# A change to a kernel

A Trainium2 kernel in raw Bass. Each change is traced through the code before it is run; then its result is given, and at the end why.

## The inputs

From the reference program:

~~~python
kernel_name = 'mk_early_fusion_d4_tok_img768_r4_f5456f'
~~~

The reference program's inputs, by name, type and shape:

~~~text
x: float32 [16, 1, 256, 256]
txt: float32 [16, 128, 192]
L0_tok_w: float32 [192, 1024]
L0_tok_b: float32 [192]
L0_attn_Wq: float32 [192, 192]
L0_attn_Wk: float32 [192, 192]
L0_attn_Wv: float32 [192, 192]
L0_ffn_router_w: float32 [8, 192]
L0_ffn_Wg: float32 [8, 768, 192]
L0_ffn_Wu: float32 [8, 768, 192]
L0_ffn_Wd: float32 [8, 192, 768]
L1_attn_Wqkv: float32 [576, 192]
L1_attn_Wproj: float32 [192, 192]
L1_attn_bproj: float32 [192]
L1_attn_s_q: float32 []
L1_attn_s_k: float32 []
L1_attn_s_v: float32 []
L1_attn_s_attn: float32 []
L1_attn_s_after: float32 []
L1_ffn_Wr: float32 [16, 192]
L1_ffn_W1: float32 [16, 192, 768]
L1_ffn_b1: float32 [16, 768]
L1_ffn_W2: float32 [16, 768, 192]
L1_ffn_b2: float32 [16, 192]
L2_attn_W_qkv: float32 [192, 576]
L2_attn_W_proj: float32 [192, 192]
L2_attn_b_proj: float32 [192]
L2_attn_gamma: float32 [192]
L2_attn_beta: float32 [192]
L2_attn_random_features: float32 [64, 16]
L2_ffn_weights_in: float32 [21, 192]
L2_ffn_weights_out: float32 [21, 192]
L3_attn_w_qkv: float32 [576, 192]
L3_attn_w_proj: float32 [192, 192]
L3_attn_b_proj: float32 [192]
L3_ffn_phi: float32 [64, 16, 192]
L3_ffn_ln_g: float32 [64, 192]
L3_ffn_ln_b: float32 [64, 192]
L3_ffn_w1: float32 [64, 192, 384]
L3_ffn_b1: float32 [64, 384]
L3_ffn_w2: float32 [64, 384, 192]
L3_ffn_b2: float32 [64, 192]
~~~

## The kernel

This version passes the check below. Parts that the changes do not touch are left out, as marked.

~~~python
from contextlib import ExitStack
import numpy as np
import concourse.bass as bass
from concourse import mybir
F32 = mybir.dt.float32
BF16 = mybir.dt.bfloat16
I32 = mybir.dt.int32
U32 = mybir.dt.uint32
ALU = mybir.AluOpType
ACT = mybir.ActivationFunctionType
AXX = mybir.AxisListType.X
B, N, D = 16, 192, 192
H2 = 96
TILES = 2 * B
T = B * N
LANES = 2
TURNS = B // LANES
HEADS, DH = 12, 16
GROUPS = 3
ROUND = 12582912.0
EPS = 1e-5
def ds(start, size):
    return bass.ds(start, size)
class Core:
    def __init__(self, nc, ctx):
# ... lines 26 to 31 stand in the diff
        return (ctx or self.ctx).enter_context(self.nc.sbuf_tensor(name, shape, dt))
    def ps(self, name, shape, ctx, dt=F32):
        return ctx.enter_context(self.nc.psum_tensor(name, shape, dt))
    def sem(self, name):
        s = self.nc.alloc_semaphore(name=name)
        self.sems.append(s)
        return s
# ... lines 39 to 45 left out
def embed(k, patchesT, tok_wT, tok_b, txt, visits):
    nc, h = k.nc, k.h
    PF, PT = 1024, 64
    FC = PF // 128
    with ExitStack() as ctx:
        pat = [k.sb(f"pat{u}", [128, FC, 128], ctx=ctx) for u in range(LANES)]
        w = k.sb("tok_w", [128, FC, D], ctx=ctx)
        bias = k.sb("tok_bias", [1, D], ctx=ctx)
# ... lines 54 to 56 left out
        pat_in, w_in, txt_in = [k.sem(f"pat_in{u}") for u in range(LANES)], k.sem("tokw_in"), k.sem("txt_in")
        consts, embedded, stored = k.sem("tok_consts"), k.sem("embedded"), k.sem("emb_stored")
        turns = B // 2 // LANES
        src = patchesT.rearrange("(c p) t -> p c t", p=128)
        block = ctx.enter_context(nc.Block())
        @block.sync
        def _(sp):
            sp.dma_start(w[:], tok_wT.rearrange("(c p) n -> p c n", p=128)).then_inc(w_in, 16)
            sp.dma_start(bias[:], tok_b).then_inc(w_in, 16)
            with sp.Fori(0, turns) as i:
                for u in range(LANES):
                    sp.wait_ge(embedded, i * LANES + u + 1)
                    sp.dma_start(pat[u][:], src[:, :, ds((i * LANES + u) * 128, 128)]).then_inc(pat_in[u], 16)
# ... lines 70 to 89 left out
        def _(pe):
            pe.wait_ge(w_in, 32)
            pe.wait_ge(consts, 3)
            with pe.Fori(0, turns) as i:
                for u in range(LANES):
                    pe.wait_ge(pat_in[u], i * 16 + 16)
                    pe.wait_ge(stored, i * LANES + u + 1)
                    pe.matmul(acc[u][:, 0:D], ones[:], bias[:], start=True, stop=False)
# ... lines 98 to 101 left out
        def _(dve):
            nc.vector.memset(k.rstd[:, 0:1], 0.0).then_inc(stored, LANES)
            nc.vector.memset(k.rstd[:, 1:2], 0.0).then_inc(embedded, LANES)
            with dve.Fori(0, turns) as i:
                for u in range(LANES):
                    dve.wait_ge(embedded, LANES + i * LANES + u + 1)
# ... lines 108 to 157 stand in the diff
            last = pe.transpose(out[:, dh * N + th * H2:dh * N + th * H2 + H2],
                                rows[:, th, dh * H2:dh * H2 + H2], k.ident[0:H2, 0:H2])
    return last
def split2(x):
    return x.rearrange("p (a n) -> p a n", a=2)
def attention0(k, WqT, WkT, WvT):
    nc, h = k.nc, k.h
    with ExitStack() as ctx:
# ... lines 166 to 168 left out
        rows, xT, qT, kT, v = (lanes(x, [H2, 2, D]) for x in ("rows", "xT", "qT", "kT", "v"))
# ... lines 170 to 172 left out
        S = {x: k.sem(f"a0_{x}") for x in (
# ... lines 174 to 179 left out
        def _(sp):
            for w, src in ((wq, WqT), (wk, WkT), (wv, WvT)):
                sp.dma_start(w[:], halves(src)).then_inc(S["w_in"], 16)
        @block.tensor
        def _(pe):
            pe.wait_ge(S["w_in"], 48)
            with pe.Fori(0, TURNS) as i:
# ... lines 187 to 221 left out
        def _(act):
            with act.Fori(0, TURNS) as i:
# ... lines 224 to 230 left out
                for u in range(LANES):
                    act.wait_ge(S["nmax"], i * LANES + u + 1)
                    for t in range(2):
                        last = nc.scalar.activation(prob[u][:, t, :], view(u, 0)[:, t, :], ACT.Exp,
                                                    bias=nmax[u][:, t:t + 1], accum_out=psum_[u][:, t:t + 1])
                    last.then_inc(S["prob"], 1)
        @block.vector
        def _(dve):
            with dve.Fori(0, TURNS) as i:
# ... lines 240 to 244 left out
                for u in range(LANES):
                    dve.wait_ge(S["scores"], i * LANES + u + 1)
                    nc.vector.tensor_reduce(nmax[u][:], view(u, 0), AXX, ALU.max, negate=True).then_inc(S["nmax"], 1)
                for u in range(LANES):
                    dve.wait_ge(S["probs_turned"], i * LANES + u + 1)
                    nc.vector.tensor_copy(probT[u][:], view(u, 1)).then_inc(S["probT"], 1)
                    nc.vector.tensor_scalar(den[u][:], psum_[u][:], float(D) ** 0.5, None, ALU.mult).then_inc(S["den"], 1)
                    dve.wait_ge(S["den"], i * LANES + u + 1)
                    nc.vector.reciprocal(rden[u][:], den[u][:]).then_inc(S["rden"], 1)
# ... lines 254 to 262 left out
FC = FF // 128
# ... lines 264 to 266 left out
def norm_and_score(k, name, routerT, logits, E, keep):
    nc, h = k.nc, k.h
    with ExitStack() as ctx:
        w = k.sb(f"{name}_router", [H2, 2, E], ctx=ctx)
        rows = [k.sb(f"{name}_rows{u}", [H2, 2, D], ctx=ctx) for u in range(LANES)]
# ... lines 272 to 274 left out
        w_in, rowed, turned, copied, kept, scored, logged = (
            k.sem(f"{name}_{x}") for x in ("w_in", "rowed", "turned", "copied", "kept", "scored", "logged"))
# ... lines 277 to 281 left out
        def _(dve):
            nc.vector.memset(rows[0][:, 0, 0:1], 0.0).then_inc(kept, LANES)
            with dve.Fori(0, TURNS) as i:
                for u in range(LANES):
                    dve.wait_ge(kept, i * LANES + u + 1)
                    normed_rows(k, rows[u], i, u).then_inc(rowed, 1)
                    if keep:
                        dve.wait_ge(rowed, i * LANES + u + 1)
                        hb = h[:, ds((i * LANES + u) * 2, 2), :]
# ... lines 291 to 296 left out
        def _(pool):
            with pool.Fori(0, TURNS) as i:
                for u in range(LANES):
                    pool.wait_ge(rowed, i * LANES + u + 1)
                    nc.gpsimd.tensor_copy(k.cent[:, ds((i * LANES + u) * 2, 2), :], rows[u][:]).then_inc(kept, 1)
# ... lines 302 to 321 left out
def route(k, name, logits, gate, wts, place_of, expert_of, E, probs_first):
# ... lines 323 to 325 left out
    with ExitStack() as ctx:
# ... lines 327 to 343 left out
        before = k.ps(f"{name}_before", [128, 512], ctx)
        total = k.ps(f"{name}_total", [128, 512], ctx)
        step, counted, to_exp, exped, masked, summed = (
            k.sem(f"{name}_{x}") for x in ("step", "counted", "to_exp", "exped", "masked", "summed"))
# ... lines 348 to 375 left out
        def _(dve):
# ... lines 377 to 381 left out
            def running_sum(a, b, n, axis):
                d = 1
                while d < n:
                    at = (lambda x, lo, hi: x[:, lo:hi]) if axis == 1 else None
# ... lines 386 to 448 left out
def add_expert_biases(k, name, gate, b2, E):
    nc, h = k.nc, k.h
    with ExitStack() as ctx:
        w = k.sb(f"{name}_b2", [E, D], ctx=ctx)
        rows = [k.sb(f"{name}_g{u}", [H2, 2, E], ctx=ctx) for u in range(LANES)]
# ... lines 454 to 456 left out
        w_in, rowed, turned, copied, summed = (k.sem(f"{name}_g{x}") for x in ("w_in", "rowed", "turned", "copied", "summed"))
# ... lines 458 to 462 left out
        def _(dve):
            with dve.Fori(0, TURNS) as i:
                for u in range(LANES):
                    nc.vector.tensor_copy(rows[u][:], gate[:, ds((i * LANES + u) * 2, 2), :]).then_inc(rowed, 1)
                for u in range(LANES):
                    dve.wait_ge(summed, i * LANES + u + 1)
                    hb = h[:, ds((i * LANES + u) * 2, 2), :]
# ... lines 470 to 491 left out
def send(k, name, visits, place_of):
    nc = k.nc
    with ExitStack() as ctx:
# ... lines 495 to 497 left out
        def _(pool):
            for t in range(TILES):
                for r in range(2):
                    pool.indirect_dma_start(out=visits, out_offset=bass.IndirectOffsetOnAxis(ap=place_of[:, r, t:t + 1], axis=0),
                                            in_=k.cent[:, t, :], in_offset=None).then_inc(sent, 16)
            pool.wait_ge(sent, 16 * 2 * TILES)
def experts(k, name, visits, answers, expert_of, E, w_in1, w_in2, w_down, b1):
# ... lines 505 to 508 left out
    with ExitStack() as ctx:
# ... lines 510 to 513 left out
        bias = None if gated else two("b1_", [128, FC])
        rows, xT = two("vrows", [128, RC, D]), two("vxT", [H2, 2, ROWS])
# ... lines 516 to 520 left out
        loaded = [k.sem(f"{name}_loaded{r}") for r in range(2)]
        rowed = [k.sem(f"{name}_vrowed{r}") for r in range(2)]
        stored = [k.sem(f"{name}_vstored{r}") for r in range(2)]
        turned, copied, lifted, gates, hidden, lowered, outed = (
            k.sem(f"{name}_v{x}") for x in ("turned", "copied", "lifted", "gates", "hidden", "lowered", "outed"))
# ... lines 526 to 528 left out
        def _(sp):
            with sp.Fori(0, NT // 2) as i:
                for r in range(2):
# ... lines 532 to 538 left out
                    else:
                        sp.dma_start(bias[r][:], b1[ds(e, 1)].rearrange("o p c -> p (o c)")).then_inc(loaded[r], 16)
# ... lines 541 to 572 left out
        def _(act):
            with act.Fori(0, NT // 2) as i:
# ... lines 575 to 577 left out
                for r in range(2):
                    n = i * 2 + r
                    for j in range(FC):
# ... lines 581 to 584 left out
                        else:
                            nc.scalar.activation(hid[r][:, j, :], pg[j % 3][:, 0:ROWS], ACT.Gelu,
                                                 bias=bias[r][:, j:j + 1]).then_inc(hidden, 1)
# ... lines 588 to 594 left out
        def _(dve):
            for at, (of, ahead) in enumerate(((stored[0], 16), (stored[1], 16), (lowered, 2), (outed, 2), (hidden, 3))):
                nc.vector.memset(out[0][:, 0, at:at + 1], 0.0).then_inc(of, ahead)
            with dve.Fori(0, NT // 2) as i:
                for r in range(2):
                    n = i * 2 + r
                    if gated:
                        for j in range(FC):
                            dve.wait_ge(gates, n * FC + j + 1)
                            nc.vector.tensor_tensor(hid[r][:, j, :], silu[j % 2][:], pg[j % 3][:, ROWS:2 * ROWS],
                                                    ALU.mult).then_inc(hidden, 1)
# ... lines 606 to 610 left out
def collect(k, name, answers, wts, place_of, parts=4):
    nc, h = k.nc, k.h
    with ExitStack() as ctx:
        got = [k.sb(f"{name}_got{r}", [H2, TILES, D], ctx=ctx) for r in range(2)]
        come = [k.sem(f"{name}_come{p}") for p in range(parts)]
        scaled, added = k.sem(f"{name}_scaled"), k.sem(f"{name}_added")
# ... lines 617 to 626 left out
        def _(dve):
            for p in range(parts):
                at = slice(p * n, p * n + n)
                dve.wait_ge(come[p], 32 * n)
                for r in range(2):
                    nc.vector.tensor_tensor(got[r][:, at, :], got[r][:, at, :],
                                            wts[r][:, at].unsqueeze(2).broadcast_to([H2, n, D]), ALU.mult).then_inc(scaled, 1)
                for r in range(2):
                    dve.wait_ge(scaled, 2 * p + r + 1)
# ... lines 636 to 657 left out
HR = HEADS // ROUNDS
# ... lines 659 to 663 left out
        for which in range(2):
# ... lines 665 to 679 left out
def attention1(k, wqk_src, wv_src, wproj_src, bias_src, steps_src):
    nc, h = k.nc, k.h
    LO, HI, TOP = -4.0, 3.0, 7.0
    with ExitStack() as ctx:
# ... lines 684 to 686 left out
        bias = k.sb("a1_bias", [H2, D], ctx=ctx)
# ... lines 688 to 692 left out
        rows, xT = lanes("rows", [H2, 2, D]), lanes("xT", [H2, 2, D])
# ... lines 694 to 698 left out
        at = lanes("at", [H2, HR, 2 * N], BF16)
# ... lines 700 to 702 left out
        S = {x: k.sem(f"a1_{x}") for x in (
            "loaded", "consts", "biased", "rows", "turned", "xT", "qkv", "scaled", "clipped", "qkv_ready", "scores",
# ... lines 705 to 707 left out
        def both(u, j):
            return split2(bank[u][0:H2, j, 0:2 * D])
        @block.sync
        def _(sp):
            sp.dma_start(wqk[:], halves(wqk_src)).then_inc(S["loaded"], 16)
            sp.dma_start(wv[:], halves(wv_src)).then_inc(S["loaded"], 16)
            sp.dma_start(wp[:], halves(wproj_src)).then_inc(S["loaded"], 16)
            sp.dma_start(bias[:], bias_src.broadcast_to([H2, D])).then_inc(S["loaded"], 16)
            sp.dma_start(s[:], steps_src.broadcast_to([128, 5])).then_inc(S["loaded"], 16)
# ... lines 717 to 724 stand in the diff
            with pe.Fori(0, TURNS) as i:
                for u in range(LANES):
                    pe.wait_ge(S["rows"], i * LANES + u + 1)
                    turn(pe, k, bank[u][0:H2, 3, :], rows[u]).then_inc(S["turned"], 1)
                for u in range(LANES):
                    pe.wait_ge(S["xT"], i * LANES + u + 1)
                    project_padded(pe, bank[u], xT[u], wqk, wv).then_inc(S["qkv"], 1)
                for r in range(ROUNDS):
# ... lines 733 to 742 left out
                    for u in range(LANES):
                        pe.wait_ge(S["at_ready"], (i * ROUNDS + r) * LANES + u + 1)
                        for n in range(HR):
                            c = (r * HR + n) * DH
                            for t in range(2):
                                for m in range(2):
                                    last = pe.matmul(bank[u][0:H2, 3, t * D + c:t * D + c + DH],
                                                     at[u][:, n, m * N + t * H2:m * N + t * H2 + H2],
# ... lines 751 to 756 left out
                for u in range(LANES):
                    pe.wait_ge(S["oT"], i * LANES + u + 1)
                    times_turned(pe, both(u, 1), oT[u], wp).then_inc(S["projected"], 1)
        @block.scalar
        def _(act):
            act.wait_ge(S["consts"], 2)
            with act.Fori(0, TURNS) as i:
                for u in range(LANES):
                    act.wait_ge(S["turned"], i * LANES + u + 1)
                    nc.scalar.activation(xT[u][:], both(u, 3), ACT.Copy).then_inc(S["xT"], 1)
                for u in range(LANES):
# ... lines 768 to 771 left out
                    nc.scalar.activation(v_s[u][:], both(u, 3), ACT.Identity, scale=inv[0:H2, 2:3]).then_inc(S["scaled"], 1)
# ... lines 773 to 777 left out
                for u in range(LANES):
                    act.wait_ge(S["out"], i * LANES + u + 1)
                    nc.scalar.activation(o_s[u][:], both(u, 3), ACT.Identity, scale=fac[0:H2, 3:4]).then_inc(S["o_scaled"], 1)
                for u in range(LANES):
                    act.wait_ge(S["o_turned"], i * LANES + u + 1)
                    nc.scalar.activation(oT[u][:], both(u, 0), ACT.Copy).then_inc(S["oT"], 1)
        @block.vector
        def _(dve):
            def rounded(out, x):
                return nc.vector.tensor_scalar(out, x, ROUND, ROUND, ALU.add, ALU.subtract)
            dve.wait_ge(S["loaded"], 80)
            nc.vector.reciprocal(inv[:], s[:]).then_inc(S["consts"], 1)
            nc.vector.tensor_scalar(fac[:, 0:1], s[:, 0:1], s[:, 1:2], DH ** -0.5 / N, ALU.mult, ALU.mult)
            nc.vector.tensor_scalar(fac[:, 2:3], s[:, 3:4], s[:, 2:3], None, ALU.mult).then_inc(S["clipped"], LANES)
            dve.wait_ge(S["consts"], 1)
            dve.wait_ge(S["clipped"], LANES)
            nc.vector.tensor_scalar(fac[:, 1:2], fac[:, 0:1], inv[:, 3:4], None, ALU.mult)
            nc.vector.tensor_scalar(fac[:, 3:4], fac[:, 2:3], inv[:, 4:5], None, ALU.mult).then_inc(S["consts"], 1)
            with dve.Fori(0, TURNS) as i:
                for u in range(LANES):
                    normed_rows(k, rows[u], i, u).then_inc(S["rows"], 1)
                for u in range(LANES):
                    dve.wait_ge(S["scaled"], i * LANES + u + 1)
# ... lines 801 to 806 left out
                for r in range(ROUNDS):
                    for u in range(LANES):
# ... lines 809 to 812 left out
                        nc.vector.tensor_scalar(at[u][:], at_c[u][:], ROUND, None, ALU.subtract).then_inc(S["at_ready"], 1)
                for u in range(LANES):
                    dve.wait_ge(S["o_scaled"], i * LANES + u + 1)
                    nc.vector.tensor_scalar(o_c[u][:], o_s[u][:], LO, HI, ALU.max, ALU.min).then_inc(S["o_clipped"], 1)
                for u in range(LANES):
                    dve.wait_ge(S["o_clipped"], i * LANES + u + 1)
# ... lines 819 to 825 stand in the diff
VA = DH + 1
def attention3(k, wqk_src, wv_src, wproj_src, bias_src):
    nc, h = k.nc, k.h
    SCALE = DH ** -0.5
    with ExitStack() as ctx:
        wqk = k.sb("a3_wqk", [H2, 2, 2 * PAD], ctx=ctx)
        wv = k.sb("a3_wv", [H2, 2, D], ctx=ctx)
        wp = k.sb("a3_wp", [H2, 2, D], ctx=ctx)
        bias = k.sb("a3_bias", [H2, D], ctx=ctx)
        def lanes(name, shape, dt=F32):
            return [k.sb(f"a3_{name}{u}", shape, dt, ctx=ctx) for u in range(LANES)]
        rows, xT = lanes("rows", [H2, 2, D]), lanes("xT", [H2, 2, D])
# ... lines 838 to 843 left out
        S = {x: k.sem(f"a3_{x}") for x in (
            "loaded", "biased", "ones", "rows", "turned", "xT", "qkv", "qkv_copied", "scores", "top", "below",
            "prob", "p_turned", "probT", "out", "rden", "o", "o_turned", "oT", "projected")}
        block = ctx.enter_context(nc.Block())
        def both(u, j):
# ... lines 849 to 854 left out
        def _(sp):
            sp.dma_start(wqk[:], halves(wqk_src)).then_inc(S["loaded"], 16)
            sp.dma_start(wv[:], halves(wv_src)).then_inc(S["loaded"], 16)
            sp.dma_start(wp[:], halves(wproj_src)).then_inc(S["loaded"], 16)
            sp.dma_start(bias[:], bias_src.broadcast_to([H2, D])).then_inc(S["loaded"], 16)
        @block.gpsimd
        def _(pool):
# ... lines 862 to 869 stand in the diff
            with pe.Fori(0, TURNS) as i:
                for u in range(LANES):
                    pe.wait_ge(S["rows"], i * LANES + u + 1)
                    turn(pe, k, bank[u][0:H2, 3, :], rows[u]).then_inc(S["turned"], 1)
                for u in range(LANES):
# ... lines 875 to 905 left out
                for u in range(LANES):
                    pe.wait_ge(S["oT"], i * LANES + u + 1)
                    times_turned(pe, both(u, 1), oT[u], wp).then_inc(S["projected"], 1)
        @block.scalar
        def _(act):
            act.wait_ge(S["ones"], LANES)
            with act.Fori(0, TURNS) as i:
                for u in range(LANES):
                    act.wait_ge(S["turned"], i * LANES + u + 1)
                    nc.scalar.activation(xT[u][:], both(u, 3), ACT.Copy).then_inc(S["xT"], 1)
                for u in range(LANES):
# ... lines 917 to 919 left out
                    nc.scalar.activation(v[u][:, :, :, 0:DH], both(u, 3).rearrange("p t (h e) -> p t h e", h=HEADS),
# ... lines 921 to 928 left out
                for u in range(LANES):
                    act.wait_ge(S["o_turned"], i * LANES + u + 1)
                    nc.scalar.activation(oT[u][:], both(u, 0), ACT.Copy).then_inc(S["oT"], 1)
        @block.vector
        def _(dve):
            with dve.Fori(0, TURNS) as i:
                for u in range(LANES):
                    normed_rows(k, rows[u], i, u).then_inc(S["rows"], 1)
                for r in range(ROUNDS):
                    for u in range(LANES):
# ... lines 939 to 941 left out
                        nc.vector.tensor_reduce(top[u][:], s4, AXX, ALU.max).then_inc(S["top"], 1)
                        dve.wait_ge(S["top"], n + 1)
                        nc.vector.tensor_tensor(below[u][:].rearrange("p n (t m) -> p n t m", t=2), s4,
                                                top[u][:].unsqueeze(3).broadcast_to([H2, HR, 2, N]),
                                                ALU.subtract).then_inc(S["below"], 1)
                for u in range(LANES):
                    dve.wait_ge(S["out"], i * LANES + u + 1)
                    nc.vector.reciprocal(rden[u][:], sums(u)[:, :, :, DH]).then_inc(S["rden"], 1)
                    dve.wait_ge(S["rden"], i * LANES + u + 1)
                    nc.vector.tensor_tensor(o[u][:].rearrange("p t (h e) -> p t h e", h=HEADS),
                                            sums(u)[:, :, :, 0:DH],
                                            rden[u][:].unsqueeze(3).broadcast_to([H2, 2, HEADS, DH]),
# ... lines 954 to 960 stand in the diff
HALF_HEADS = HEADS // 2
PAIRS = HEADS // 2
def attention2(k, wqkv_src, feat_src, wproj_src, bias_src):
    nc, cent = k.nc, k.cent
    EPS_N = 1e-6 * FEATURES
    with ExitStack() as ctx:
        w = k.sb("a2_w", [H2, 2, 3 * D], ctx=ctx)
        wp = k.sb("a2_wp", [H2, 2, D], ctx=ctx)
        bias = k.sb("a2_bias", [H2, D], ctx=ctx)
# ... lines 970 to 973 left out
        rows, xT, qT, kT, q2, k2 = (lanes(x, [H2, 2, D]) for x in ("rows", "xT", "qT", "kT", "q2", "k2"))
# ... lines 975 to 981 left out
        S = {x: k.sem(f"a2_{x}") for x in (
# ... lines 983 to 985 left out
        def both(u, j):
# ... lines 987 to 990 left out
        def _(sp):
            sp.dma_start(w[:], halves(wqkv_src)).then_inc(S["loaded"], 16)
            sp.dma_start(wp[:], halves(wproj_src)).then_inc(S["loaded"], 16)
            sp.dma_start(bias[:], bias_src.broadcast_to([H2, D])).then_inc(S["loaded"], 16)
# ... lines 995 to 1002 left out
        def _(pe):
            pe.wait_ge(S["loaded"], 80)
            with pe.Fori(0, TURNS) as i:
# ... lines 1006 to 1008 left out
                for u in range(LANES):
# ... lines 1010 to 1016 left out
                    times_turned(pe, both(u, 2), xT[u], w[:, :, 2 * D:3 * D]).then_inc(S["qkv"], 1)
# ... lines 1018 to 1053 left out
                for u in range(LANES):
                    pe.wait_ge(S["oT"], i * LANES + u + 1)
                    times_turned(pe, both(u, 3), oT[u], wp).then_inc(S["projected"], 1)
        @block.scalar
        def _(act):
            act.wait_ge(S["preset"], 2 * LANES)
            with act.Fori(0, TURNS) as i:
                for u in range(LANES):
                    act.wait_ge(S["turned"], i * LANES + u + 1)
                    nc.scalar.activation(xT[u][:], both(u, 0), ACT.Copy).then_inc(S["xT"], 1)
                for u in range(LANES):
# ... lines 1065 to 1069 left out
                    nc.scalar.activation(v[u][:, :, :, 0:DH], both(u, 2).rearrange("p t (h e) -> p t h e", h=HEADS),
# ... lines 1071 to 1079 left out
                for u in range(LANES):
                    act.wait_ge(S["o_turned"], i * LANES + u + 1)
                    nc.scalar.activation(oT[u][:], both(u, 2), ACT.Copy).then_inc(S["oT"], 1)
        @block.vector
        def _(dve):
            dve.wait_ge(S["preset"], 2 * LANES)
            with dve.Fori(0, TURNS) as i:
                for u in range(LANES):
                    normed_rows(k, rows[u], i, u).then_inc(S["rows"], 1)
                for u in range(LANES):
                    dve.wait_ge(S["kv_sums"], i * LANES + u + 1)
                    src = bank[u][:, 0, 0:PAIRS * 2 * VA].rearrange("p (a e) -> p a e", a=PAIRS)
                    nc.vector.tensor_copy(kv[u][0:64, :, 0:VA], src[0:64, :, 0:VA])
                    nc.vector.tensor_copy(kv[u][64:128, :, VA:2 * VA], src[64:128, :, VA:2 * VA]).then_inc(S["kv"], 1)
                for u in range(LANES):
# ... lines 1095 to 1097 left out
                    nc.vector.reciprocal(rden[u][:], den[u][:]).then_inc(S["rden"], 1)
                    dve.wait_ge(S["rden"], i * LANES + u + 1)
                    nc.vector.tensor_tensor(o[u][:].rearrange("p t (h e) -> p t h e", h=HEADS),
                                            sums(u)[:, :, :, 0:DH],
                                            rden[u][:].unsqueeze(3).broadcast_to([H2, 2, HEADS, DH]),
                                            ALU.mult).then_inc(S["o"], 1)
                for u in range(LANES):
                    dve.wait_ge(S["projected"], i * LANES + u + 1)
                    nc.vector.tensor_tensor(y[u][:], both(u, 3), rows[u][:], ALU.add).then_inc(S["y"], 1)
                    dve.wait_ge(S["y"], i * LANES + u + 1)
                    nc.vector.tensor_tensor(cent[:, ds((i * LANES + u) * 2, 2), :], y[u][:],
                                            bias[:].unsqueeze(1).broadcast_to([H2, 2, D]), ALU.add)
def add_normed(k, gamma_src, beta_src, parts=4):
    nc, h, cent = k.nc, k.h, k.cent
    with ExitStack() as ctx:
# ... lines 1113 to 1119 stand in the diff
        def _(sp):
            sp.dma_start(gamma[:], gamma_src.broadcast_to([H2, D])).then_inc(loaded, 16)
            sp.dma_start(beta[:], beta_src.broadcast_to([H2, D])).then_inc(loaded, 16)
        @block.gpsimd
        def _(pool):
            pool.wait_ge(loaded, 32)
            for p in range(parts):
                at = slice(p * n, p * n + n)
                nc.gpsimd.tensor_tensor(h[:, at, :], h[:, at, :], beta[:].unsqueeze(1).broadcast_to([H2, n, D]),
                                        ALU.add).then_inc(moved, 1)
# ... lines 1130 to 1147 stand in the diff
DEPTH = 11
def walk_tree(k, logits, coeff):
    nc = k.nc
    LAST = NODES - 1
    with ExitStack() as ctx:
        def big(x, n=NODES):
            return k.sb(f"tree_{x}", [H2, TILES, n], ctx=ctx)
        seen, right, act, got = big("seen"), big("right"), big("gelu"), big("got")
        a, b = big("a", 1), big("b", 1)
        step, gelued = k.sem("tree_step"), k.sem("tree_gelued")
# ... lines 1158 to 1162 left out
        def _(dve):
            done = [0]
            def link(ins):
                done[0] += 1
                ins.then_inc(step, 1)
                dve.wait_ge(step, done[0])
# ... lines 1169 to 1174 left out
            while first <= LAST:
                end = min(2 * first + 1, NODES)
                here = slice(first, end)
                link(tt(got[:, :, here], seen[:, :, here], act[:, :, here], ALU.mult))
                whole = min(end, (NODES - 1) // 2)
                if whole > first:
                    up = slice(first, whole)
                    lo, hi = 2 * first + 1, 2 * whole + 1
                    for x, out in ((seen, seen), (got, coeff)):
                        link(tt(out[:, :, lo + 1:hi:2], x[:, :, up], right[:, :, up], ALU.mult))
                        link(tt(out[:, :, lo:hi:2], x[:, :, up], out[:, :, lo + 1:hi:2], ALU.subtract))
                if end > max(whole, first):
                    up = slice(max(whole, first), end)
                    if 2 * first + 1 <= LAST:
                        link(nc.vector.tensor_reduce(a[:], seen[:, :, up], AXX, ALU.add))
# ... lines 1190 to 1204 left out
SLOTS = EXPERTS3 * PER
# ... lines 1206 to 1208 left out
QC = QS // 128
# ... lines 1210 to 1212 left out
def slots_prepare(k, phiT, xnT, xr, phi, token_row):
    nc = k.nc
    EPS_PHI = 1e-6
    with ExitStack() as ctx:
        sq = k.sb("sp_sq", [H2, 2, SLOTS], ctx=ctx)
        norm, root, scale = (k.sb(f"sp_{x}", [H2, 2, PER], ctx=ctx) for x in ("norm", "root", "scale"))
        rows = [k.sb(f"sp_rows{u}", [H2, 2, D], ctx=ctx) for u in range(LANES)]
# ... lines 1220 to 1222 left out
        S = {x: k.sem(f"sp_{x}") for x in ("loaded", "squared", "normed", "step", "rooted", "scaled", "ones", "rows",
# ... lines 1224 to 1230 left out
        def _(act):
            act.wait_ge(S["loaded"], 16)
            nc.scalar.activation(sq[:], raw[:], ACT.Square).then_inc(S["squared"], 1)
            act.wait_ge(S["normed"], 1)
            nc.scalar.activation(root[:], norm[:], ACT.Sqrt).then_inc(S["rooted"], 1)
# ... lines 1236 to 1251 left out
        def _(pe):
            with pe.Fori(0, TURNS) as i:
# ... lines 1254 to 1256 left out
                for u in range(LANES):
                    pe.wait_ge(S["scaled"], 1)
# ... lines 1259 to 1269 left out
        def _(dve):
            dve.wait_ge(S["squared"], 1)
            nc.vector.tensor_reduce(scale[:], sq[:].rearrange("c a (n p) -> c a p n", p=PER), AXX, ALU.add).then_inc(S["step"], 1)
            dve.wait_ge(S["step"], 1)
            nc.vector.tensor_scalar(norm[:], scale[:], EPS_PHI, None, ALU.add).then_inc(S["normed"], 1)
            dve.wait_ge(S["rooted"], 1)
            nc.vector.reciprocal(scale[:], root[:]).then_inc(S["step"], 1)
            dve.wait_ge(S["step"], 2)
# ... lines 1278 to 1281 left out
            last.then_inc(S["scaled"], 1)
# ... lines 1283 to 1296 left out
def slots_ffn(k, a):
    nc, h, cent = k.nc, k.h, k.cent
    with ExitStack() as ctx:
# ... lines 1300 to 1309 left out
        total = k.sb("s_total", [H2, TILES], ctx=ctx)
# ... lines 1311 to 1313 left out
        ln_g, ln_b, b2 = (k.sb(f"s_{n}", [H2, 2, EXPERTS3], ctx=ctx) for n in ("ln_g", "ln_b", "b2"))
# ... lines 1315 to 1319 left out
        stats, mv = lanes("stats", [128, QC, 6]), lanes("mv", [128, QC, 2])
        ssum, ssq, var, rstd = (lanes(x, [128, QC]) for x in ("ssum", "ssq", "var", "rstd"))
# ... lines 1322 to 1328 left out
        S = {x: k.sem(f"s_{x}") for x in (
# ... lines 1330 to 1333 left out
        loaded = [k.sem(f"s_loaded{r}") for r in range(2)]
        block = ctx.enter_context(nc.Block())
        def pair(u, j, rows=128, n=N):
# ... lines 1337 to 1348 left out
        def _(pool):
# ... lines 1350 to 1354 left out
            with pool.Fori(0, QUARTERS) as q:
                with pool.Fori(0, TURNS) as i:
# ... lines 1357 to 1360 left out
                    for u in range(LANES):
                        n = q * B + i * LANES + u
                        pool.wait_ge(S["var"], n + 1)
                        nc.gpsimd.tensor_tensor(rstd[u][:], var[u][:], half[:], ALU.pow).then_inc(S["rstd"], 1)
                with pool.Fori(0, TURNS) as i:
                    for u in range(LANES):
                        n = q * B + i * LANES + u
                        pool.wait_ge(S["summed"], n + 1)
# ... lines 1369 to 1372 left out
        def _(pe):
            pe.wait_ge(S["ones"], LANES)
            with pe.Fori(0, QUARTERS) as q:
# ... lines 1376 to 1438 left out
                with pe.Fori(0, TURNS) as i:
# ... lines 1440 to 1446 left out
                    for u in range(LANES):
# ... lines 1448 to 1453 left out
                        last.then_inc(S["summed"], 1)
# ... lines 1455 to 1491 left out
        def _(dve):
            nc.vector.memset(cent[:], 0.0)
            nc.vector.memset(total[:], 0.0).then_inc(S["cleared"], 1)
            nc.vector.memset(ssum[0][:], 0.0).then_inc(S["slots"], LANES)
            nc.vector.memset(ssum[1][:], 0.0).then_inc(S["summed"], LANES)
# ... lines 1497 to 1499 left out
            with dve.Fori(0, QUARTERS) as q:
                nc.vector.tensor_copy(quarter[:], phi[:, :, ds(q * QS, QS)]).then_inc(S["quarter"], 1)
                with dve.Fori(0, TURNS) as i:
                    for u in range(LANES):
                        dve.wait_ge(S["logits"], q * B + i * LANES + u + 1)
                        nc.vector.tensor_reduce(slot_low[u][:], pair(u, 0), AXX, ALU.max, negate=True).then_inc(S["slot_low"], 1)
                    for u in range(LANES):
                        dve.wait_ge(S["low_turned"], q * B + i * LANES + u + 1)
                        nc.vector.tensor_tensor(slot_row[u][:], bank[u][0:QC, 2, 0:128].unsqueeze(1).broadcast_to([QC, QC, 128]),
                                                k.ident[0:QC, 0:QC].unsqueeze(2).broadcast_to([QC, QC, 128]),
                                                ALU.mult).then_inc(S["slot_row"], 1)
                    for u in range(LANES):
# ... lines 1512 to 1515 left out
                        nc.vector.tensor_copy(ssum[u][:], pair(u, 2, 128, XA)[:, :, D]).then_inc(S["step"], 1)
                        dve.wait_ge(S["step"], n + 1)
# ... lines 1518 to 1522 left out
                    for u in range(LANES):
                        n = q * B + i * LANES + u
                        dve.wait_ge(S["aggr"], n + 1)
                        nc.vector.tensor_tensor(var[u][:], mv[u][:, :, 1], ssq[u][:], ALU.add).then_inc(S["var"], 1)
                    for u in range(LANES):
                        n = q * B + i * LANES + u
                        dve.wait_ge(S["rstd"], n + 1)
                        for c in range(QC):
                            last = nc.vector.tensor_scalar(normed[u][:, c, :], pair(u, 2, 128, XA)[:, c, 0:D],
                                                           mv[u][:, c, 0:1], rstd[u][:, c:c + 1], ALU.subtract, ALU.mult)
                        last.then_inc(S["normed"], 1)
                with dve.Fori(0, QE // 2) as i:
                    for r in range(2):
# ... lines 1536 to 1538 left out
                        for d in range(2):
                            last = nc.vector.tensor_scalar(xa[r][:, d, :],
                                                           rowsT[:, d, ds(i * 2 + r, 1), :, :].rearrange("c o b p -> c (o b p)"),
                                                           ln_g[:, d, ds(e, 1)], ln_b[:, d, ds(e, 1)], ALU.mult, ALU.add)
                        last.then_inc(S["affine"], 1)
                with dve.Fori(0, TURNS) as i:
# ... lines 1545 to 1549 left out
                    for u in range(LANES):
                        n = q * B + i * LANES + u
                        dve.wait_ge(S["summed"], LANES + n + 1)
                        at = ds((i * LANES + u) * 2, 2)
                        got = pair(u, 1, H2, XA)
                        nc.vector.tensor_tensor(cent[:, at, :], cent[:, at, :], got[:, :, 0:D], ALU.add)
                        nc.vector.tensor_tensor(total[:, at], total[:, at], got[:, :, D], ALU.add).then_inc(S["added"], 1)
            dve.wait_ge(S["added"], QUARTERS * B)
            nc.vector.reciprocal(rtotal[:], total[:]).then_inc(S["finish"], 1)
            dve.wait_ge(S["finish"], 1)
            nc.vector.tensor_tensor(cent[:], cent[:], rtotal[:].unsqueeze(2).broadcast_to([H2, TILES, D]),
                                    ALU.mult).then_inc(S["finish"], 1)
            dve.wait_ge(S["finish"], 2)
            nc.vector.tensor_tensor(h[:], h[:], cent[:], ALU.add)
def load_h(k, a):
    s = k.sem("inj")
# ... lines 1566 to 1568 left out
            sp.dma_start(k.h[:], a["inject"].rearrange("b (a p) d -> p (b a) d", p=H2)).then_inc(s, 16)
            sp.wait_ge(s, 16)
def build(nc, a, out, stages=99, inject=None):
    with ExitStack() as ctx:
        k = Core(nc, ctx)
        rows = tiles_of(16) * ROWS
# ... lines 1575 to 1597 stand in the diff
            steps = [lambda: embed(k, a["patchesT"], a["L0_tok_wT"], a["L0_tok_b"], a["txt"], visits), lambda: load_h(k, a)] + steps[inject:]
        for step in steps[:stages]:
            step()
            if len(nc.free_semaphores) < 60:
                k.layer_done()
        stored = k.sem("out_stored")
# ... lines 1604 to 1608 left out
def layout(x):
# ... lines 1610 to 1624 left out
    for n in ("W1", "W2", "b2"):
# ... lines 1626 to 1630 left out
    for at, qkv, proj, bias in (("L1_attn", "Wqkv", "Wproj", "bproj"), ("L3_attn", "w_qkv", "w_proj", "b_proj")):
        a[f"{at}_WqkT"] = padded(x[f"{at}_{qkv}"][0:2 * D])
        a[f"{at}_WvT"] = x[f"{at}_{qkv}"][2 * D:].T
        a[f"{at}_WprojT"] = x[f"{at}_{proj}"].T
        a[f"{at}_{bias}"] = x[f"{at}_{bias}"].reshape(1, D)
# ... lines 1636 to 1665 left out
~~~

## The check

Each version is built for the chip and then run in the instruction-level simulator with its race detector on. The run must end, and the outputs must be finite and agree with the reference within bounds. A version can fail by a data race, a semaphore race, a deadlock, NaN or inf, wrong values, a read of memory that it has not written, or a refusal by the build. The simulator fills memory that was never written with NaN and refuses most reads of bytes that still belong to an earlier tile. The race detector takes semaphore waits and drains, with what follows from them, as order. Queue order serves between TensorE's matmuls and transposes, except in the row-tile case below; on another engine it does not order a compute instruction's write after an earlier compute instruction's read, whatever the distance. It also counts as data races, when nothing orders them, two engines on one PSUM bank and 32-partition quadrant, reads included; two matmuls from different row tiles of one tiling mode into one bank and quadrant; and two Pool instructions in which different Q7 cores both read or both write the same 16 partitions, the cores being counted from each operand's start partition. A wait on an engine's compute instruction covers its earlier compute instructions. Most reads of SBUF or PSUM bytes last written under another tensor's name are refused, padding included.

## Change 1, to the kernel above

~~~diff
--- before.py
+++ after.py
@@ -26,6 +26,7 @@
         self.nc, self.ctx, self.sems = nc, ctx, []
         self.h = self.sb("h", [H2, TILES, D])
         self.cent = self.sb("cent", [H2, TILES, D])
+        self.mean = self.sb("mean", [H2, TILES])
         self.rstd = self.sb("rstd", [H2, TILES])
         self.ident = self.sb("ident", [128, 128])
     def sb(self, name, shape, dt=F32, ctx=None):
@@ -108,50 +109,47 @@
                     t = (i * LANES + u) * 4
                     nc.vector.tensor_copy(h[0:PT, ds(t, 1), :], acc[u][0:PT, None, 0:D])
                     nc.vector.tensor_copy(h[0:PT, ds(t + 2, 1), :], acc[u][PT:2 * PT, None, 0:D]).then_inc(stored, 1)
-def center(k, name, src=None, parts=4):
-    nc, cent, rstd = k.nc, k.cent, k.rstd
-    h = k.h if src is None else src
-    with ExitStack() as ctx:
-        sq = k.sb(f"{name}_sq", [H2, TILES, D], ctx=ctx)
-        total = k.sb(f"{name}_sum", [H2, TILES], ctx=ctx)
-        mean = k.sb(f"{name}_mean", [H2, TILES], ctx=ctx)
-        var = k.sb(f"{name}_var", [H2, TILES], ctx=ctx)
-        std = k.sb(f"{name}_std", [H2, TILES], ctx=ctx)
-        summed, meaned, centered, squared = (k.sem(f"{name}_{x}") for x in ("summed", "meaned", "centered", "squared"))
-        varied, rooted = k.sem(f"{name}_varied"), k.sem(f"{name}_rooted")
-        n = TILES // parts
+def norm_stats(k, name, src=None):
+    nc = k.nc
+    x = k.h if src is None else src
+    with ExitStack() as ctx:
+        stats = k.sb(f"{name}_stats", [H2, TILES, 6], ctx=ctx)
+        both, apart, squares, spread, var, std, warm = (
+            k.sb(f"{name}_{x}", [H2, TILES], ctx=ctx) for x in ("both", "apart", "squares", "spread", "var", "std", "warm"))
+        stepped, varied, rooted, warmed = (k.sem(f"{name}_{x}") for x in ("stepped", "varied", "rooted", "warmed"))
         block = ctx.enter_context(nc.Block())
         @block.vector
         def _(dve):
-            for p in range(parts):
-                at = slice(p * n, p * n + n)
-                nc.vector.tensor_reduce(total[:, at], h[:, at, :], AXX, ALU.add).then_inc(summed, 1)
-                dve.wait_ge(summed, p + 1)
-                nc.vector.tensor_scalar(mean[:, at], total[:, at], 1.0 / D, None, ALU.mult).then_inc(meaned, 1)
-                dve.wait_ge(meaned, p + 1)
-                nc.vector.tensor_tensor(cent[:, at, :], h[:, at, :],
-                                        mean[:, at].unsqueeze(2).broadcast_to([H2, n, D]),
-                                        ALU.subtract).then_inc(centered, 1)
-            for p in range(parts):
-                at = slice(p * n, p * n + n)
-                dve.wait_ge(squared, p + 1)
-                nc.vector.tensor_reduce(total[:, at], sq[:, at, :], AXX, ALU.add).then_inc(summed, 1)
-            dve.wait_ge(summed, 2 * parts)
-            nc.vector.tensor_scalar(var[:], total[:], 1.0 / D, EPS, ALU.mult, ALU.add).then_inc(varied, 1)
+            nc.vector.memset(warm[:], 1.0).then_inc(warmed, 1)
+            for t in range(TILES):
+                last = nc.vector.bn_stats(stats[:, t, :], x[:, t, :])
+            last.then_inc(stepped, 1)
+            dve.wait_ge(stepped, 1)
+            nc.vector.tensor_tensor(both[:], stats[:, :, 1], stats[:, :, 4], ALU.add)
+            nc.vector.tensor_tensor(apart[:], stats[:, :, 1], stats[:, :, 4], ALU.subtract)
+            nc.vector.tensor_tensor(squares[:], stats[:, :, 2], stats[:, :, 5], ALU.add).then_inc(stepped, 1)
+            dve.wait_ge(stepped, 2)
+            nc.vector.tensor_scalar(k.mean[:], both[:], 0.5, None, ALU.mult)
+            nc.vector.scalar_tensor_tensor(out=spread[:], in0=apart[:], scalar=0.25, in1=apart[:],
+                                           op0=ALU.mult, op1=ALU.mult)
+            nc.vector.tensor_scalar(both[:], squares[:], 1.0 / D, EPS, ALU.mult, ALU.add).then_inc(stepped, 1)
+            dve.wait_ge(stepped, 3)
+            nc.vector.tensor_tensor(var[:], spread[:], both[:], ALU.add).then_inc(varied, 1)
             dve.wait_ge(rooted, 1)
-            nc.vector.reciprocal(rstd[:], std[:])
+            nc.vector.reciprocal(k.rstd[:], std[:])
         @block.scalar
         def _(act):
-            for p in range(parts):
-                at = slice(p * n, p * n + n)
-                act.wait_ge(centered, p + 1)
-                nc.scalar.activation(sq[:, at, :], cent[:, at, :], ACT.Square).then_inc(squared, 1)
+            act.wait_ge(warmed, 1)
+            nc.scalar.activation(std[:], warm[:], ACT.Sqrt).then_inc(warmed, 1)
+            act.wait_ge(warmed, 2)
             act.wait_ge(varied, 1)
             nc.scalar.activation(std[:], var[:], ACT.Sqrt).then_inc(rooted, 1)
 def normed_rows(k, out, i, u):
-    b2 = (i * LANES + u) * 2
-    return k.nc.vector.tensor_tensor(out[:], k.cent[:, ds(b2, 2), :],
-                                     k.rstd[:, ds(b2, 2)].unsqueeze(2).broadcast_to([H2, 2, D]), ALU.mult)
+    for t in range(2):
+        at = ds((i * LANES + u) * 2 + t, 1)
+        last = k.nc.vector.tensor_scalar(out[:, t:t + 1, :], k.h[:, at, :], k.mean[:, at], k.rstd[:, at],
+                                         ALU.subtract, ALU.mult)
+    return last
 def turn(pe, k, out, rows):
     for dh in range(2):
         for th in range(2):
@@ -717,8 +715,12 @@
         @block.gpsimd
         def _(pool):
             pool.wait_ge(S["loaded"], 80)
-            nc.gpsimd.tensor_tensor(h[:], h[:], bias[:].unsqueeze(1).broadcast_to([H2, TILES, D]),
-                                    ALU.add).then_inc(S["biased"], 1)
+            with pool.Fori(0, TURNS) as i:
+                for u in range(LANES):
+                    pool.wait_ge(S["rows"], i * LANES + u + 1)
+                    hb = h[:, ds((i * LANES + u) * 2, 2), :]
+                    nc.gpsimd.tensor_tensor(hb, hb, bias[:].unsqueeze(1).broadcast_to([H2, 2, D]),
+                                            ALU.add).then_inc(S["biased"], 1)
         @block.tensor
         def _(pe):
             pe.wait_ge(S["loaded"], 80)
@@ -819,7 +821,7 @@
                     rounded(o[u][:], o_c[u][:]).then_inc(S["o_ready"], 1)
                 for u in range(LANES):
                     dve.wait_ge(S["projected"], i * LANES + u + 1)
-                    dve.wait_ge(S["biased"], 1)
+                    dve.wait_ge(S["biased"], i * LANES + u + 1)
                     hb = h[:, ds((i * LANES + u) * 2, 2), :]
                     nc.vector.scalar_tensor_tensor(out=hb, in0=both(u, 1), scalar=s[0:H2, 4:5], in1=hb,
                                                    op0=ALU.mult, op1=ALU.add)
@@ -862,8 +864,12 @@
             for u in range(LANES):
                 nc.gpsimd.memset(v[u][:], 1.0).then_inc(S["ones"], 1)
             pool.wait_ge(S["loaded"], 64)
-            nc.gpsimd.tensor_tensor(h[:], h[:], bias[:].unsqueeze(1).broadcast_to([H2, TILES, D]),
-                                    ALU.add).then_inc(S["biased"], 1)
+            with pool.Fori(0, TURNS) as i:
+                for u in range(LANES):
+                    pool.wait_ge(S["rows"], i * LANES + u + 1)
+                    hb = h[:, ds((i * LANES + u) * 2, 2), :]
+                    nc.gpsimd.tensor_tensor(hb, hb, bias[:].unsqueeze(1).broadcast_to([H2, 2, D]),
+                                            ALU.add).then_inc(S["biased"], 1)
         @block.tensor
         def _(pe):
             pe.wait_ge(S["loaded"], 64)
@@ -954,7 +960,7 @@
                                             ALU.mult).then_inc(S["o"], 1)
                 for u in range(LANES):
                     dve.wait_ge(S["projected"], i * LANES + u + 1)
-                    dve.wait_ge(S["biased"], 1)
+                    dve.wait_ge(S["biased"], i * LANES + u + 1)
                     hb = h[:, ds((i * LANES + u) * 2, 2), :]
                     nc.vector.tensor_tensor(hb, both(u, 1), hb, ALU.add)
 FEATURES = 64
@@ -1113,7 +1119,7 @@
         gamma = k.sb("gamma", [H2, D], ctx=ctx)
         beta = k.sb("beta", [H2, D], ctx=ctx)
         scaled = k.sb("an_scaled", [H2, TILES, D], ctx=ctx)
-        loaded, step, moved = k.sem("an_loaded"), k.sem("an_step"), k.sem("an_moved")
+        loaded, scaled_, moved, grown = (k.sem(f"an_{x}") for x in ("loaded", "scaled_up", "moved", "grown"))
         n = TILES // parts
         block = ctx.enter_context(nc.Block())
         @block.sync
@@ -1130,18 +1136,19 @@
         @block.vector
         def _(dve):
             for p in range(parts):
-                at = slice(p * n, p * n + n)
-                nc.vector.tensor_tensor(scaled[:, at, :], cent[:, at, :],
-                                        k.rstd[:, at].unsqueeze(2).broadcast_to([H2, n, D]), ALU.mult).then_inc(step, 1)
+                for t in range(p * n, p * n + n):
+                    last = nc.vector.tensor_scalar(scaled[:, t, :], cent[:, t, :], k.mean[:, t:t + 1], k.rstd[:, t:t + 1],
+                                                   ALU.subtract, ALU.mult)
+                last.then_inc(scaled_, 1)
             dve.wait_ge(loaded, 32)
             for p in range(parts):
                 at = slice(p * n, p * n + n)
-                dve.wait_ge(step, p + 1)
+                dve.wait_ge(scaled_, p + 1)
                 nc.vector.tensor_tensor(cent[:, at, :], scaled[:, at, :], gamma[:].unsqueeze(1).broadcast_to([H2, n, D]),
-                                        ALU.mult).then_inc(step, 1)
+                                        ALU.mult).then_inc(grown, 1)
             for p in range(parts):
                 at = slice(p * n, p * n + n)
-                dve.wait_ge(step, parts + p + 1)
+                dve.wait_ge(grown, p + 1)
                 dve.wait_ge(moved, p + 1)
                 nc.vector.tensor_tensor(h[:, at, :], h[:, at, :], cent[:, at, :], ALU.add)
 NODES = 21
@@ -1575,23 +1582,23 @@
         visits = nc.dram_tensor("visits", (rows, D), F32, kind="Internal").ap()
         steps = [
             lambda: embed(k, a["patchesT"], a["L0_tok_wT"], a["L0_tok_b"], a["txt"], visits),
-            lambda: center(k, "n0"),
+            lambda: norm_stats(k, "n0"),
             lambda: attention0(k, a["L0_attn_WqT"], a["L0_attn_WkT"], a["L0_attn_WvT"]),
-            lambda: center(k, "n1"),
+            lambda: norm_stats(k, "n1"),
             lambda: moe(k, "f0", 8, visits, a["L0_ffn_router_wT"], a["L0_ffn_WgT"], a["L0_ffn_WuT"], a["L0_ffn_WdT"], None, None),
-            lambda: center(k, "n2"),
+            lambda: norm_stats(k, "n2"),
             lambda: attention1(k, a["L1_attn_WqkT"], a["L1_attn_WvT"], a["L1_attn_WprojT"], a["L1_attn_bproj"], a["L1_attn_steps"]),
-            lambda: center(k, "n3"),
+            lambda: norm_stats(k, "n3"),
             lambda: moe(k, "f1", 16, visits, a["L1_ffn_WrT"], a["L1_ffn_W1"], None, a["L1_ffn_W2"], a["L1_ffn_b1"], a["L1_ffn_b2"]),
-            lambda: center(k, "n4"),
+            lambda: norm_stats(k, "n4"),
             lambda: attention2(k, a["L2_attn_Wqkv"], a["L2_attn_features"], a["L2_attn_Wproj"], a["L2_attn_b_proj"]),
-            lambda: center(k, "n5", src=k.cent),
+            lambda: norm_stats(k, "n5", src=k.cent),
             lambda: add_normed(k, a["L2_attn_gamma"], a["L2_attn_beta"]),
-            lambda: center(k, "n6"),
+            lambda: norm_stats(k, "n6"),
             lambda: tree_ffn(k, a["L2_ffn_weights_inT"], a["L2_ffn_weights_out"]),
-            lambda: center(k, "n7"),
+            lambda: norm_stats(k, "n7"),
             lambda: attention3(k, a["L3_attn_WqkT"], a["L3_attn_WvT"], a["L3_attn_WprojT"], a["L3_attn_b_proj"]),
-            lambda: center(k, "n8"),
+            lambda: norm_stats(k, "n8"),
             lambda: slots_ffn(k, a),
         ]
         if inject is not None:
~~~

### Trace

1. The diff, hunk by hunk.
   - `Core`: a new persistent SBUF tensor `mean`, [96, 32] F32, 128 bytes per partition.
   - `center` becomes `norm_stats`: `stats` [96, 32, 6], seven [96, 32] scratch tensors, and semaphores `stepped`, `varied`, `rooted`, `warmed`. It writes `k.mean` and `k.rstd` and no longer writes `cent`. The 24 KiB `sq` is gone.
   - `normed_rows`: two `tensor_scalar` per image, reading `k.h`, `k.mean` and `k.rstd` in place of `k.cent`.
   - `attention1` Pool: the single bias add over `h` becomes 16 adds, each behind `S["rows"]`.
   - `attention1` DVE: the `biased` threshold becomes per image.
   - `attention3` Pool and DVE: the same two changes.
   - `add_normed`: `step` is split into `scaled_` and `grown`; scaling goes tile by tile with `mean` and `rstd`.
   - `build`: each `center` call becomes `norm_stats`, n5 with `src=k.cent`.

2. `mean`: is it written before its first read? Step `n0` runs before `attention0`, and `nc.vector.tensor_scalar(k.mean[:], both[:], 0.5, None, ALU.mult)` writes all 96 x 32 values. Every listed consumer comes after a `norm_stats`. Space in the norm stage falls, since `sq` alone held 32*192*4 = 24576 bytes.

3. `norm_stats` arithmetic. Each `bn_stats` takes 192 values into six columns. The code treats columns 1 and 4 as two half means, and 2 and 5 as two sums of squared deviations. With equal halves of 96, the mean is half the sum of means, and the variance is (M2a+M2b)/192 plus 0.25*(ma-mb)^2. `both` (second use), `spread` and `var` compute exactly that, with EPS added. The Trainium skill does not say the column layout, but the formulas are coherent with that one.

4. `norm_stats`, the `warmed` and `rooted` chain. DVE memset brings `warmed` to 1; ACT waits for 1, writes `std` and brings it to 2. ACT waits for 2, then for `varied` 1, then overwrites `std` and increments `rooted`. Is the double write of `std` ordered? `act.wait_ge(warmed, 2)` lies between them. Could two increments meet one wait? ACT's increment follows the wait for DVE's, so there is only one way to reach each value. The final reciprocal waits for `rooted` 1.

5. `norm_stats`, the DVE chain by hand. The 32 `bn_stats` write separate tiles of `stats`; the last one brings `stepped` to 1, and a wait covers the earlier ones. Three `tensor_tensor` write `both`, `apart` and `squares`, and the last brings `stepped` to 2. DVE then waits for 2. So far each read follows a waited write.
   After that wait come three instructions with no wait between them:
   - X: `nc.vector.tensor_scalar(k.mean[:], both[:], 0.5, None, ALU.mult)` reads `both`.
   - Y: `scalar_tensor_tensor(out=spread[:], in0=apart[:], ...)` reads `apart`.
   - Z: `nc.vector.tensor_scalar(both[:], squares[:], 1.0 / D, EPS, ALU.mult, ALU.add).then_inc(stepped, 1)` writes `both`.
   Does anything order Z's write after X's read of the same 128 bytes per partition? X carries no increment. The last wait, `dve.wait_ge(stepped, 2)`, stands before X, and the next, `dve.wait_ge(stepped, 3)`, stands after Z and is met by Z itself. Only queue order on the Vector engine is left. The Trainium skill describes a pipeline flush after each Vector instruction but warns that it is not a visibility fence and gives a case where a following instruction on the same engine reads stale data. The check states that queue order outside TensorE does not order a compute instruction's write after an earlier compute instruction's read, whatever the distance, so Y in between is no help. X and Z are an unordered pair on `both`, in every call, starting with `n0`.

6. Is the pair really one set of bytes? `both` is one [96, 32] tensor from the generator, not two slots, and each instruction takes `both[:]` in full. The overlap is complete. The removed `center` had `dve.wait_ge(meaned, p + 1)` after the instruction that read `total`, so its later rewrite of `total` was behind a wait; the new `both` has no such line.

7. `normed_rows` and the writers of `h`. In `attention1`, turn 0: DVE reads `h` tiles 0-1 (u=0) and 2-3 (u=1), bringing `rows` to 1 and 2. Pool waits for 1, then 2, before adding bias to tiles 0-1 and 2-3. A middle trip, i=4, u=1: image 9, wait for 10, tiles 18-19. The last: image 15, wait for 16, tiles 30-31. The increment sits on the second `tensor_scalar`, which covers the first. DVE's residual update waits for `biased` i*2+u+1 and `projected`, so Pool's write is finished. DVE reading later images touches other tiles.

8. `attention3` has the same counts. Its Pool first writes `v` and then `h`, separate tensors, with all Pool operands starting at partition 0, so each Q7 core keeps its own 16 partitions. Could the new waits close a cycle? Pool waits only for `rows`, incremented at the head of each DVE turn before any `biased` wait of that turn. There is no cycle.

9. `norm_and_score` with `keep`: `dve.wait_ge(rowed, i * LANES + u + 1)` stands between the read of `h` in `normed_rows` and the use of `hb`. The lines that write `hb` are left out, but the wait precedes them. Pool's copy into `cent` now has no rival reader in `normed_rows`. For `attention0` the closing write of `h` is left out and is not judged.

10. `add_normed`: four parts of 8 tiles. `scaled_` reaches 4; the rewrite of `cent[:, at, :]` for part p waits for `scaled_` p+1, which covers the eight reads of that part. `grown` p+1 and `moved` p+1 precede the update of `h`. n5 reads `cent` and leaves it intact, as this step needs.

11. Weighing. The counts, arithmetic and new `h` accesses hold. The one fault found is the write of `both` by Z after its read by X with no wait between. It is present on every schedule and in the first `norm_stats`, ahead of any output comparison. Values would probably still be right, so the expected first failure is the race detector's report of a data race.

Verdict before the run: it fails with a data race (chance of passing: 5 in 100).

### Result

The version failed with a data race.

~~~text
RaceCondition: Single-core race (core 0)
WRITE(n0_both) without proper synchronization with prior op READ(n0_both) which is DVE instruction #55, but this WRITE is only synchronized with DVE instructions through #54.
Prior Instruction I-262 : DVE TensorScalarPtr wait:S[n0_stepped]>=2 out=[dt.float32@mean_set:[[32, 96], [1, 32]]] in=[dt.float32@n0_both_set:[[32, 96], [1, 32]], 0.5] op0=AluOpType.mult reverse0=False op1=AluOpType.bypass reverse1=False apply_transpose=False is_tensor_scalar_addr=False is_scalar_tensor_tensor=False is_tensor_tensor_scan=False negate_second_output=False 
Current Instruction I-264 : DVE TensorScalarPtr out=[dt.float32@n0_both_set:[[32, 96], [1, 32]]] in=[dt.float32@n0_squares_set:[[32, 96], [1, 32]], 0.005208333333333333, 0.00001] op0=AluOpType.mult reverse0=False op1=AluOpType.add reverse1=False apply_transpose=False is_tensor_scalar_addr=False is_scalar_tensor_tensor=False is_tensor_tensor_scan=False negate_second_output=False  update:S[n0_stepped]++1
~~~

## Trying a fix

Step 5 found this: its X is I-262, DVE instruction #55, and its Z is I-264, ordered only through #54 on `n0_both`. The repair can take the write off `both`; computing in place in `squares` removes the pair without another wait.

~~~diff
--- before.py
+++ after.py
@@ -133,7 +133,7 @@
             nc.vector.scalar_tensor_tensor(out=spread[:], in0=apart[:], scalar=0.25, in1=apart[:],
                                            op0=ALU.mult, op1=ALU.mult)
-            nc.vector.tensor_scalar(both[:], squares[:], 1.0 / D, EPS, ALU.mult, ALU.add).then_inc(stepped, 1)
+            nc.vector.tensor_scalar(squares[:], squares[:], 1.0 / D, EPS, ALU.mult, ALU.add).then_inc(stepped, 1)
             dve.wait_ge(stepped, 3)
-            nc.vector.tensor_tensor(var[:], spread[:], both[:], ALU.add).then_inc(varied, 1)
+            nc.vector.tensor_tensor(var[:], spread[:], squares[:], ALU.add).then_inc(varied, 1)
             dve.wait_ge(rooted, 1)
             nc.vector.reciprocal(k.rstd[:], std[:])
~~~

`squares` is written before `stepped` reaches 2, then read and rewritten by one elementwise instruction over the same elements; `var` reads it after the wait for 3. `both` is never rewritten within the block. Counts, space and values stay the same. The main risk is a second fault hidden behind this early stop, likely in left-out lines that write `h` after `normed_rows` reads it, as at the end of `attention0`. Chance of passing: 77 in 100.

The patched version passed the check.

The run confirms that writing the scaled sum in place in `squares` cures the fault in the simulator; the patched version was not run on a chip. The patch adds no wait, semaphore or tensor and gives up no part of the change. The forecast's hidden fault after `normed_rows` was a guess at left-out lines, and the check reported none. The printed code shows no second place to mend.

## Why change 1 failed

The deciding rule is the check's: queue order on an engine other than TensorE does not order a compute instruction's write after an earlier compute instruction's read, whatever the distance. In the removed `center`, the reader of `total` carried `meaned`, and DVE waited for it before `total` was rewritten.

Harm on a chip is unclear. The pair here is a write after a read, while the Trainium skill's VectorE page reports stale reads after writes on that engine and describes a flush that holds back the next operation. Neither version was run on a chip.

The trace in hindsight. The prediction of a data race was right. Steps 5 and 6 decided it, and both hold. Step 3 rests on an assumed column layout of `bn_stats`, and step 9 on left-out lines that write `hb`. Step 8 says that Pool waits only for `rows`; it also waits once for `loaded` to reach 64, which the four DMAs of the sync queue raise without waiting for anything, so the conclusion that there is no cycle stands. The patched version keeps the `bn_stats` formulas and the per-image `biased` waits, so its pass supports, for the simulator, what steps 3, 7 and 8 concluded.

To carry over. When a change reuses a scratch tensor on an engine other than TensorE, check that a wait or a drain, or an order that follows from them, puts every earlier read of those bytes before the new write; an intervening instruction does not count under this check.
